# A change to a kernel

A Trainium2 kernel in raw Bass. Each change is traced through the code before it is run; then its result is given, and at the end why.

## The inputs

The reference program's inputs, by name, type and shape:

~~~text
L0_attn_x: float32 [8, 512, 128]
L0_attn_Wg: float32 [128, 128]
L0_attn_bg: float32 [128]
L0_attn_Wi: float32 [128, 128]
L0_attn_bi: float32 [128]
L0_attn_A: float32 [128]
L0_attn_Bp: float32 [128]
L0_attn_Cp: float32 [128]
L0_attn_Dp: float32 [128]
L0_attn_gamma: float32 [128]
L0_attn_beta: float32 [128]
L0_attn_Wfg: float32 [128, 128]
L0_attn_bfg: float32 [128]
L0_attn_Wfu: float32 [128, 128]
L0_attn_bfu: float32 [128]
L0_attn_Wfd: float32 [128, 128]
L0_attn_bfd: float32 [128]
L0_attn_Wo: float32 [128, 128]
L0_attn_bo: float32 [128]
L0_ffn_Wg: float32 [128, 12]
L0_ffn_Wup: float32 [12, 128, 512]
L0_ffn_bup: float32 [12, 512]
L0_ffn_Wdown: float32 [12, 512, 128]
L0_ffn_bdown: float32 [12, 128]
~~~

## The kernel

This version passes the check below. Parts that the changes do not touch are left out, as marked.

~~~python
from contextlib import ExitStack
import concourse.bass as bass
from concourse import mybir
F32 = mybir.dt.float32
BF16 = mybir.dt.bfloat16
U32 = mybir.dt.uint32
I32 = mybir.dt.int32
ALU = mybir.AluOpType
ACT = mybir.ActivationFunctionType
AX = mybir.AxisListType
P = 128
D = 128
HID = 512
C = HID // P
E = 12
EX = E + 1
K = 3
T = 4096
NH = 2
NT = T // P // NH
NQ = NT // 4
NTL = (K * NT * P + E * (P - 1)) // P
NG = (NTL + 3) // 4
CAP = NT * P + P
# ... lines 25 to 31 stand in the diff
RSQRT_SEED = float(0x5F3759DF)
COUNTS = "worked out on the chip from counts of at most a half's tokens"
NPH = 4
TILES = [(n, n % 2, k) for n in range(NPH) for k in range(NTL)]
# ... lines 36 to 78 stand in the diff
        return NG * n + k // 4 + 1
    if k == NTL - 1 and n + 1 < NPH:
        return NG * (n + 1)
    return None
def ring():
    used, last, n = {}, {}, 0
# ... lines 85 to 95 left out
        for step in SLOTS["P"][i]:
# ... lines 97 to 101 left out
class Tick:
    def __init__(self, sem):
        self.sem, self.n = sem, 0
    def on(self, i):
        i.then_inc(self.sem, 1)
        self.n += 1
        return self.n
def macaron_kernel(nc, a, out):
    with ExitStack() as ctx:
        def sb(name, shape, dt=F32):
            return ctx.enter_context(nc.sbuf_tensor(name, shape, dt))
        def sem(name):
            return ctx.enter_context(nc.semaphore(name))
        psum = [ctx.enter_context(nc.psum_tensor(f"ps{i}", [P, 512], F32)) for i in range(8)]
        HB, YB = psum[0:2], psum[2:4]
        xs = [nc.dram_tensor(f"xs{h}", [ROWS, DX[h]], F32, kind="Internal").ap() for h in range(NH)]
        ys = [nc.dram_tensor(f"ys{h}", [NTL * P, D], F32, kind="Internal").ap() for h in range(NH)]
        yk = nc.dram_tensor("yk", [K * NT * P, D], F32, kind="Internal").ap()
        WU = [sb(f"WU{i}", [P, HID]) for i in range(NW)]
        WD = sb("WD", [P, E, HID])
        BU = sb("BU", [P, E * C])
        BD = sb("BD", [P, E * D])
        X = sb("X", [P, NH * NT, D])
        XN = [sb(f"XN{h}", [P, NT, DX[h]]) for h in range(NH)]
# ... lines 126 to 133 left out
        ioei, ioe = sb("ioei", [P, EX], I32), sb("ioe", [P, EX])
        capi, cap = sb("capi", [P, EX], I32), sb("cap", [P, EX])
        ioci, ioc = sb("ioci", [P, NT], I32), sb("ioc", [P, NT])
        iotli, iotl = sb("iotli", [P, NTL], I32), sb("iotl", [P, NTL])
        toki = sb("toki", [P, NT], I32)
        gl = sb("gl", [P, 1])
        one = sb("one", [P, EX])
        pad = sb("pad", [P, DX[1]])
# ... lines 142 to 146 left out
        st6 = [sb(f"st6{c}", [P, 4, 6]) for c in range(NQ)]
        mv = [sb(f"mv{c}", [P, 4, 2]) for c in range(NQ)]
        v1, nr, na, nb = ([sb(f"{n}{c}", [P, 4]) for c in range(NQ)] for n in ("v1", "nr", "na", "nb"))
        IX = [sb(f"IX{c}", [P, 4, 8], U32) for c in range(NQ)]
        WHO = [sb(f"WHO{c}", [P, 4, K]) for c in range(NQ)]
        OH4 = sb("OH4", [P, NQ, K, 4, E], BF16)
        OH = [OH4[:, c] for c in range(NQ)]
        M = [sb(f"M{c}", [P, 4, E], BF16) for c in range(NQ)]
        SLF4, SLD4 = sb("SLF4", [P, NQ, K, 4]), sb("SLD4", [P, NQ, K, 4])
        tk4 = sb("tk4", [P, NQ, K, 4, E])
        SY = [sb(f"SY{h}", [P, NQ, K, 4], U32) for h in range(NH)]
        M01, SL2, tk = sb("M01", [P, 4, E]), sb("SL2", [P, 4, E]), sb("tk", [P, K, 4, E])
        V = [sb(f"V{h}", [P, NT, 8]) for h in range(NH)]
        dV, eV = sb("dV", [P, NT, K]), sb("eV", [P, NT, K])
        sV, rV = sb("sV", [P, NT]), sb("rV", [P, NT])
        WK = [sb(f"WK{h}", [P, NT, K]) for h in range(NH)]
# ... lines 163 to 169 stand in the diff
        eP = [sb(f"eP{n}", [1, E], U32) for n in range(NPH)]
        xl = [sb(f"xl{i}", [P, 4, DX[1]]) for i in range(NXL)]
        xT = [sb(f"xT{i}", [P, 512]) for i in range(2)]
        hT = [sb(f"hT{i}", [P, HID]) for i in range(3)]
        Ys = [sb(f"Ys{i}", [P, 4, D]) for i in range(NYS)]
        eq, dk = sb("eq", [P, 4, 2]), sb("dk", [P, 4])
        row = [sb(f"row{i}", [P, 4], U32) for i in range(NROW)]
        YG = sb("YG", [P, NT, K, D])
        s_x = [sem(f"s_x{i}") for i in range(NH * NQ)]
        s_wg, s_v, s_bur, s_bor, s_b3, s_wdn, s_bd = (sem(n) for n in (
            "s_wg", "s_v", "s_bur", "s_bor", "s_b3", "s_wdn", "s_bd"))
# ... lines 181 to 188 stand in the diff
        s_xl = [sem(f"s_xl{i}") for i in range(NXL)]
# ... lines 190 to 198 stand in the diff
        s_fy = [sem(f"s_fy{q}") for q in range(NQ)]
        xv = a["x"].rearrange("b s d -> (b s) d").rearrange("(t p) d -> p t d", p=P)
        ov = out.rearrange("b s d -> (b s) d").rearrange("(t p) d -> p t d", p=P)
        wup = a["ffn_Wup"].rearrange("e p n -> (e p) n")
# ... lines 203 to 215 left out
        def table(e, t, g, top):
            return nc.values_load_multi_w_load_instructions(
                t[0:1, 4 * g:4 * g + size(g)], engines=(e.engine,), min_val=0, max_val=top,
                skip_runtime_bounds_check_because=COUNTS)[1]
# ... lines 220 to 226 stand in the diff
            e.dma_start(wgate[:], a["ffn_Wg"]).then_inc(s_wg, 16)
            for q in range(1, NQ):
                load_x(q)
            e.dma_start(bur[:], a["ffn_bup"].rearrange("e (c d) -> (e c) d", d=P)).then_inc(s_bur, 16)
# ... lines 231 to 243 left out
            for h in range(NH):
                e.dma_start(xs[h][E * CAP:ROWS, :], pad[:, 0:DX[h]]).then_inc(s_pad[h], 16)
# ... lines 246 to 248 left out
            def load_w(i):
                n, h, k = TILES[i]
                if k % 4 == 0:
                    e.wait_ge(s_tab, n + 1)
                    for j, v in enumerate(table(e, eD[n], k // 4, D * (E - 1))):
                        w_at[j] = v
                if i >= NW:
                    e.wait_ge(s_up, i - NW + 1)
                e.dma_start(WU[i % NW][:], wup[bass.ds(w_at[k % 4], P), :]).then_inc(s_w[i % NW], 16)
            def load_rows(m):
                n, g = m // NG, m % NG
                h = n % 2
                e.wait_ge(s_tab, n + 1)
                at = table(e, eR[n], g, ROWS - P)
                e.wait_ge(s_sc[h], 16 * K * NT * (n // 2 + 1))
                e.wait_ge(s_pad[h], 16 * (1 + E * (n // 2 + 1)))
                if m >= NXL:
                    e.wait_ge(s_xp, m - NXL + 1)
                if m >= 3 * NG + NXL:
# ... lines 268 to 319 stand in the diff
                e.wait_ge(s_cb[q], 3)
                for k in range(K):
                    src = yk.rearrange("(k t p) d -> k p t d", k=K, p=P)[k]
                    e.dma_start(YG[:, 4 * q:4 * q + 4, k, :], src[:, 4 * q:4 * q + 4, :]).then_inc(s_fy[q], 16)
            e.wait_ge(s_fin, 4)
# ... lines 325 to 327 left out
            e.wait_ge(s_fin, 5)
# ... lines 329 to 331 left out
            e.wait_ge(s_fin, 6)
            store(7)
            e.wait_ge(s_out, 16 * NH * NQ)
        @block.gpsimd
        def _(e):
# ... lines 337 to 345 left out
            e.iota(toki[:], [[P, NT]], base=0, channel_multiplier=1).then_inc(s_iota, 1)
# ... lines 347 to 352 left out
            def scatter_x(h, q, p):
                r = 4 * (2 * p + h) + q
                e.wait_ge(s_xn, r + 1)
                e.wait_ge(s_sx, r + 1)
                if p:
                    e.wait_ge(s_xp, NG * (h + 1))
                for j in range(4):
                    for k in range(K):
                        e.indirect_dma_start(
# ... lines 362 to 379 stand in the diff
                e.wait_ge(s_Y, i + 1)
                e.wait_ge(s_row, g + 1)
                e.indirect_dma_start(
                    yk, bass.IndirectOffsetOnAxis(row[g % NROW][:, k % 4:k % 4 + 1], 0),
                    Ys[(3 * NG + g) % NYS][:, k % 4, :], None,
                    bounds_check=K * NT * P - 1, oob_is_err=False).then_inc(s_yk[(3 * NG + g) % NYS], 16)
            for i in range(-1, 3 * NTL):
                for kind, h, q, p in SLOTS["G"][i]:
                    if kind == "K":
# ... lines 389 to 398 stand in the diff
            wd_at = {}
            def bank(step, u=0):
                b, before = USED[step][u]
                if before:
# ... lines 403 to 408 left out
            def side(step):
                kind, h, q, p = step
                r, c = 4 * (2 * p + h) + q + 1, 4 * h + q + 1
                xrq = [XN[h][:, 4 * q + j, 0:D] for j in range(4)]
                if kind == "T":
                    e.wait_ge(s_xn, r)
                    turn4(bank(step), xrq).then_inc(s_tp, 1)
                elif kind == "L":
                    e.wait_ge(s_te, r)
# ... lines 418 to 420 left out
                    i.then_inc(s_lg, 1)
                elif kind == "K":
                    e.wait_ge(s_m, r)
# ... lines 424 to 461 left out
            def turn_x(m):
                n, g = m // NG, m % NG
                ps = bank(("X", m, 0, 0))
                e.wait_ge(s_xl[m % NXL], landed(m))
                for j in range(size(g)):
                    i = e.transpose(ps[:, j * P:(j + 1) * P], xl[m % NXL][:, j, 0:D], ident[:])
                i.then_inc(s_xp, 1)
                e.wait_ge(s_tab, n + 1)
                for j, v in enumerate(table(e, eW[n], g, HID * (E - 1))):
                    wd_at[(m, j)] = v
            def up(i):
                n, h, k = TILES[i]
                m, j = NG * n + k // 4, k % 4
                e.wait_ge(s_w[i % NW], 16 * (i // NW + 1))
                e.wait_ge(s_xh, m + 1)
                if i >= 2:
                    e.wait_ge(s_h, i - 1)
                for c in range(C):
                    x = e.matmul(HB[i % 2][:, c * P:(c + 1) * P], WU[i % NW][:, c * P:(c + 1) * P],
                                 xT[m % 2][:, j * P:(j + 1) * P], start=True, stop=True)
                x.then_inc(s_up, 1)
            def down(i):
                n, h, k = TILES[i]
                r = wd_at.pop((NG * n + k // 4, k % 4))
                e.wait_ge(s_h, i + 1)
                if i >= 2:
                    e.wait_ge(s_Y, i - 1)
                for c in range(C):
                    x = e.matmul(YB[i % 2][:, 0:D], hT[i % 3][:, c * P:(c + 1) * P], WDf[:, bass.ds(r + c * P, P)],
                                 start=(c == 0), stop=(c == C - 1))
                x.then_inc(s_dn, 1)
            e.wait_ge(s_id, 1)
            e.wait_ge(s_bur, 16)
            e.transpose(bank(("B", 0, 0, 0))[:, 0:E * C], bur[:], ident[0:E * C, 0:E * C]).then_inc(s_but, 1)
            e.wait_ge(s_lt, 1)
            e.wait_ge(s_wg, 16)
            for step in SLOTS["P"][-1]:
                side(step)
            turn_x(0)
# ... lines 501 to 516 stand in the diff
                e.matmul(psum[4 + x][:], ident[:], X[:, 4 * g:4 * g + 4, :].rearrange("p t d -> p (t d)"),
                         start=True, stop=False)
                for k in range(K):
# ... lines 520 to 524 left out
        def _(e):
            b_at = {}
            def side(step):
                kind, h, q, p = step
                r, c = 4 * (2 * p + h) + q + 1, 4 * h + q + 1
                xrq = [XN[h][:, 4 * q + j, 0:D] for j in range(4)]
                ps = [psum[b] for b, _ in USED.get(step, [])]
                if kind == "T":
                    e.wait_ge(s_tp, r)
                    e.activation(sT[q][:], ps[0][:], ACT.Copy).then_inc(s_te, 1)
                elif kind == "G":
                    e.wait_ge(s_l1, c)
                    e.wait_ge(s_sc[h], 16 * K * NT)
                    for j in range(4):
# ... lines 539 to 544 stand in the diff
                elif kind in ("A2", "A5"):
                    e.wait_ge(*((s_g2, c) if kind == "A2" else (s_g5, c)))
                    half, whole = (bgh, vec["bg"]) if kind == "A2" else (bfgh, vec["bfg"])
                    e.wait_ge(s_ac, 1)
                    e.activation(tg[q][:], ps[0][:], ACT.Tanh, bias=half[:, 0:1], scale=0.5)
                    e.activation(ag[q][:], ps[0][:], ACT.Identity, bias=whole[:, 0:1]).then_inc(
                        s_a2 if kind == "A2" else s_a5, 1)
                elif kind == "A3":
                    e.wait_ge(s_l3, c)
                    for j in range(4):
                        i = e.activation(xrq[j], ps[0][:, j * P:(j + 1) * P], ACT.Identity, bias=na[q][:, j:j + 1],
                                         scale=nr[q][:, j:j + 1])
                    i.then_inc(s_n3, 1)
# ... lines 558 to 561 left out
                elif kind == "A6":
                    e.wait_ge(s_p6, c)
                    e.activation(sT[q][:], ps[0][:], ACT.Identity, bias=vec["bfd"][:, 0:1], scale=0.5).then_inc(s_e6, 1)
                elif kind == "Z":
                    n = 2 * p + h
                    e.wait_ge(s_dV, n + 1)
                    e.activation(eV[:], dV[:], ACT.Exp).then_inc(s_eV, 1)
                    e.activation(gl[:], gl[:], ACT.Gelu)
            def turn_x(m):
                n, g = m // NG, m % NG
                w = size(g) * P
                e.wait_ge(s_tab, n + 1)
                for j, v in enumerate(table(e, eB[n], g, C * (E - 1))):
                    b_at[(m, j)] = v
                e.wait_ge(s_xp, m + 1)
                if m >= 2:
                    n2, g2 = (m - 2) // NG, (m - 2) % NG
                    e.wait_ge(s_up, NTL * n2 + 4 * g2 + size(g2))
                e.activation(xT[m % 2][:, 0:w], psum[USED[("X", m, 0, 0)][0][0]][:, 0:w], ACT.Copy).then_inc(s_xh, 1)
            def gelu(i):
# ... lines 582 to 586 left out
                for c in range(C):
                    x = e.activation(hT[i % 3][:, c * P:(c + 1) * P], HB[i % 2][:, c * P:(c + 1) * P], ACT.Gelu,
                                     bias=BU[:, bass.ds(b + c, 1)])
                x.then_inc(s_h, 1)
            e.wait_ge(s_but, 1)
            e.activation(BU[:], psum[USED[("B", 0, 0, 0)][0][0]][:, 0:E * C], ACT.Copy).then_inc(s_bu, 1)
            for step in SLOTS["A"][-1]:
                side(step)
            turn_x(0)
# ... lines 596 to 601 stand in the diff
                    side(step)
            for x, q in enumerate((0, 2)):
                e.wait_ge(s_fy[q], 16 * K)
# ... lines 605 to 609 left out
            for x, q in enumerate((0, 2)):
                g = NQ + q
                e.wait_ge(s_fp, x + 1)
                e.activation(X[:, 4 * g:4 * g + 4, :].rearrange("p t d -> p (t d)"), psum[4 + x][:], ACT.Copy
                             ).then_inc(s_fe, 1)
        @block.vector
# ... lines 616 to 625 stand in the diff
                dv.on(i)
                e.wait_ge(s_dv, dv.n)
                dv.on(e.tensor_scalar(v1[q][:], mv[q][:, :, 1], eps, None, ALU.add))
                e.wait_ge(s_dv, dv.n)
                dv.on(e.tensor_scalar(nr[q][:].bitcast(I32), v1[q][:].bitcast(I32), -0.5, RSQRT_SEED, ALU.mult, ALU.add))
                e.wait_ge(s_dv, dv.n)
                dv.on(e.tensor_tensor(na[q][:], v1[q][:], nr[q][:], ALU.mult))
                for n in range(3):
                    e.wait_ge(s_dv, dv.n)
                    dv.on(e.scalar_tensor_tensor(nb[q][:], na[q][:], -0.5, nr[q][:], ALU.mult, ALU.mult))
                    e.wait_ge(s_dv, dv.n)
                    if n < 2:
# ... lines 638 to 659 stand in the diff
                g = 4 * h + q
                xq = [X[:, 4 * g + j, :] for j in range(4)]
                ps = [psum[b] for b, _ in USED.get(step, [])]
                who = XN[1][:, 4 * q:4 * q + 4, D:D + K] if h else WHO[q][:]
                if kind == "N":
                    if p == 0:
# ... lines 666 to 676 stand in the diff
                    e.wait_ge(s_lg, r)
                    if p:
                        e.wait_ge(s_sc[h], 16 * K * NT)
# ... lines 680 to 697 left out
                    e.tensor_tensor(M[q][:], M01[:], OH[q][:, 2, :, :], ALU.add).then_inc(s_m, 1)
                elif kind == "K":
                    ct = ps[0]
                    before = cap[:, 0:E] if q == 0 else RC[h][:, (q - 1) % 2, :]
                    e.wait_ge(s_ct, r)
                    if p:
                        e.wait_ge(s_sc[h], 16 * K * NT)
# ... lines 705 to 709 left out
                    dv.on(e.tensor_tensor(
                        tk[:, :, :, :].rearrange("p k t e -> p k (t e)"),
                        OH[q][:, :, :, :].rearrange("p k t e -> p k (t e)"),
                        SL2[:, :, :].rearrange("p t e -> p (t e)").rearrange("p (o n) -> p o n", o=1).to_broadcast(
                            [P, K, 4 * E]), ALU.mult))
                    e.wait_ge(s_dv, dv.n)
# ... lines 716 to 726 stand in the diff
                    e.wait_ge(s_a2, c)
                    e.scalar_tensor_tensor(ag[q][:], i2[:], vec["bi"][:, 0:1], ag[q][:], ALU.add, ALU.mult).then_inc(s_c1, 1)
                    e.wait_ge(s_c1, c)
                    dv.on(e.scalar_tensor_tensor(tg[q][:], tg[q][:], 1.0, ag[q][:], ALU.add, ALU.mult))
                elif kind == "C2":
                    e.wait_ge(s_dv, dv.n)
                    dv.on(e.tensor_tensor_scan(sT[q][:], vec["A"][:, 0:1].to_broadcast([P, 512]), tg[q][:], 0.0,
                                               ALU.mult, ALU.add))
                    dv.on(e.tensor_scalar(ag[q][:], tg[q][:], cD[:, 0:1], None, ALU.mult))
                    e.wait_ge(s_dv, dv.n)
                    e.scalar_tensor_tensor(sT[q][:], sT[q][:], cB[:, 0:1], ag[q][:], ALU.mult, ALU.add).then_inc(s_c2, 1)
# ... lines 738 to 745 stand in the diff
                    e.wait_ge(s_a5, c)
                    dv.on(e.scalar_tensor_tensor(ag[q][:], i5[:], vec["bfu"][:, 0:1], ag[q][:], ALU.add, ALU.mult))
                    e.wait_ge(s_dv, dv.n)
                    e.scalar_tensor_tensor(tg[q][:], tg[q][:], 1.0, ag[q][:], ALU.add, ALU.mult).then_inc(s_u5, 1)
                elif kind == "A7":
# ... lines 751 to 820 stand in the diff
                if n == 3:
                    e.wait_ge(s_xl[m % NXL], landed(m))
                    dv.on(e.tensor_tensor(
                        eq[:, 0:k, :], xl[m % NXL][:, 0:k, D + 1:D + K],
                        EF[n][:, 4 * g:4 * g + k].rearrange("p (j o) -> p j o", o=1).to_broadcast([P, k, 2]), ALU.is_equal))
                    e.wait_ge(s_dv, dv.n)
                    dv.on(e.scalar_tensor_tensor(dk[:, 0:k], eq[:, 0:k, 1], 2.0, eq[:, 0:k, 0], ALU.mult, ALU.add))
                    e.wait_ge(s_dv, dv.n)
                    if g >= NROW:
                        e.wait_ge(*stored(m - NROW))
                    e.scalar_tensor_tensor(row[g % NROW][:, 0:k], dk[:, 0:k], float(NT * P), xl[m % NXL][:, 0:k, DX[1] - 1],
                                           ALU.mult, ALU.add).then_inc(s_row, 1)
                for j, v in enumerate(table(e, eD[n], g, D * (E - 1))):
                    bd_at[(m, j)] = v
            def bias_down(i):
                n, h, k = TILES[i]
                e.wait_ge(s_dn, i + 1)
                m = NG * n + k // 4
                if k % 4 == 0 and m >= NYS:
                    e.wait_ge(*stored(m - NYS))
                e.tensor_tensor(Ys[m % NYS][:, k % 4, :], YB[i % 2][:, 0:D], BD[:, bass.ds(bd_at.pop((m, k % 4)), D)],
                                ALU.add).then_inc(s_Y, 1)
# ... lines 843 to 847 left out
            e.memset(pad[:, DX[1] - 1:DX[1]], OUTSIDE).then_inc(s_cst, 1)
# ... lines 849 to 855 left out
            for n in range(3):
                e.tensor_copy(bob[n][:], bor[n][:]).then_inc(s_bp, 1)
                e.wait_ge(s_bp, 2 * n + 1)
                if n < 2:
                    e.tensor_tensor(bor[n + 1][:], bor[n][:], bob[n][:], ALU.subtract).then_inc(s_bp, 1)
# ... lines 861 to 866 left out
            e.tensor_scalar(cD[:], vec["Dp"][:], 0.5, None, ALU.mult)
            dv.on(e.tensor_tensor(bc[:], vec["Bp"][:], vec["Cp"][:], ALU.mult))
            e.wait_ge(s_dv, dv.n)
# ... lines 870 to 879 stand in the diff
            for q in (1, 3):
                g = NQ + q
                e.wait_ge(s_fy[q], 16 * K)
                for k in range(K):
                    for j in range(4):
# ... lines 885 to 888 left out
                        if k == K - 1 and j == 3:
                            i.then_inc(s_fin, 1)
# ... lines 891 to 911 left out
~~~

## The check

Each version is built for the chip and then run in the instruction-level simulator with its race detector on. The run must end, and the outputs must be finite and agree with the reference within bounds. A version can fail by a data race, a semaphore race, a deadlock, NaN or inf, wrong values, a read of memory that it has not written, or a refusal by the build. The simulator fills memory that was never written with NaN and refuses most reads of bytes that still belong to an earlier tile.

## Change 1, to the kernel above

~~~diff
--- before.py
+++ after.py
@@ -25,7 +25,7 @@
 ROWS = E * CAP + P
 DX = (D, D + 4)
 OUTSIDE = 1.0e5
-NW = 4
+NW = 6
 NXL = 3
 NYS = 6
 NROW = 7
@@ -36,43 +36,57 @@
 NI = len(TILES)
 def size(g):
     return min(4, NTL - 4 * g)
-FIRST = [("V", "N", 0), ("PA", "T", 0), ("V", "N", 1), ("PV", "L", 0), ("PA", "T", 1), ("PVG", "K", 0), ("V", "N", 2),
-         ("PV", "L", 1), ("PA", "T", 2), ("PVG", "K", 1), ("V", "N", 3), ("PV", "L", 2), ("PA", "T", 3),
+FIRST = [("VA", "N", 0), ("PA", "T", 0), ("VA", "N", 1), ("PV", "L", 0), ("PA", "T", 1), ("PVG", "K", 0), ("VA", "N", 2),
+         ("PV", "L", 1), ("PA", "T", 2), ("PVG", "K", 1), ("VA", "N", 3), ("PV", "L", 2), ("PA", "T", 3),
          ("PVG", "K", 2), ("PV", "L", 3), ("PVG", "K", 3)]
-ROUTE = [("V", "N", 0), ("PA", "T", 1), ("PV", "L", 3), ("PVG", "K", 5)]
-CHAIN = [("G", "Y", 0), ("V", "G0", 0), ("V", "G1", 1), ("V", "G2", 2), ("V", "S1", 3), ("A", "G", 4), ("PA", "A1", 5),
-         ("PA", "A2", 6), ("V", "C1", 7), ("V", "C2", 8), ("P", "A3", 9), ("V", "S3", 9), ("A", "A3", 10),
-         ("PA", "A4", 11), ("PA", "A5", 12), ("V", "U5", 13), ("PA", "A6", 14), ("PV", "A7", 15), ("V", "N", 16),
-         ("PA", "T", 18), ("PV", "L", 19), ("PVG", "K", 21)]
-CHAIN_AT = (9, 16, 23, 30)
-TABLE_AT = (42, 53, 53)
-FINAL_AT = (14, 28, 42)
+ROUTE = [("V", "N", 0), ("V", "N'", 1), ("A", "N", 2), ("PA", "T", 3), ("PV", "L", 4), ("PVG", "K", 6)]
+ROUTE_AT = (2, 9, 16, 23)
+CHAIN = [("V", "G0", -4), ("V", "G1", -3), ("V", "G2", -1), ("V", "G3", 0), ("V", "S1", 1), ("A", "G", 2), ("PA", "A1", 3),
+         ("PA", "A2", 4), ("V", "C1", 5), ("V", "C2", 6), ("P", "A3", 7), ("V", "S3", 7), ("V", "S3'", 8), ("A", "A3", 9),
+         ("PA", "A4", 10), ("PA", "A5", 11), ("V", "U5", 12), ("PA", "A6", 13), ("PV", "A7", 14), ("V", "N", 15),
+         ("V", "N'", 16), ("A", "N", 17), ("PA", "T", 18), ("PV", "L", 19), ("PVG", "K", 20)]
+CHAIN_AT = (14, 20, 26, 32)
+TABLES = [("V", "Z0", 0), ("A", "Z", 1), ("V", "Z1", 1), ("V", "Z2", 2), ("V", "Z3", 3), ("V", "Z4", 4)]
+TABLES_AT = (30, 53, 53)
+FINAL_AT = tuple(10 + (17 * t) // 4 for t in range(NT))
 def schedule():
-    slots = {x: {i: [] for i in range(-1, NI + 3)} for x in "PAVGS"}
+    slots = {x: {i: [] for i in range(-1, NI)} for x in "PAVGS"}
     def put(engines, i, kind, h, q, p):
         for x in engines:
             slots[x][i].append((kind, h, q, p))
+    def tables(i, h, p):
+        for engines, kind, at in TABLES:
+            put(engines, i + at, kind, h, 0, p)
+        for x in range(E // 2):
+            put("S", min(i + 1 + x, NTL * (2 * p + h) - 4), "P", h, x, p)
     for engines, kind, q in FIRST:
         put(engines, -1, kind, 0, q, 0)
-    put("VAS", -1, "Z", 0, 0, 0)
+        if kind == "N":
+            put("V", -1, "N'", 0, q, 0)
+    for engines, kind, _ in TABLES:
+        put(engines, -1, kind, 0, 0, 0)
+    for x in range(E // 2):
+        put("S", -1, "P", 0, x, 0)
     for q in range(NQ):
         for engines, kind, at in ROUTE:
-            put(engines, 4 + 9 * q + at, kind, 1, q, 0)
-    put("VAS", TABLE_AT[0], "Z", 1, 0, 0)
+            put(engines, ROUTE_AT[q] + at, kind, 1, q, 0)
+    tables(TABLES_AT[0], 1, 0)
     for n in (1, 2):
         h = n - 1
         for q in range(NQ):
-            put("G", NTL * n + 4, "Y", h, q, 0)
-            for engines, kind, at in CHAIN[1:]:
+            put("G", NTL * n, "Y", h, q, 0)
+        for q in range(NQ):
+            for engines, kind, at in CHAIN:
                 put(engines, NTL * n + CHAIN_AT[q] + at, kind, h, q, 1)
-        put("VAS", NTL * n + TABLE_AT[n], "Z", h, 0, 1)
-    for q in range(NQ):
-        at = NTL * 3 + FINAL_AT[q] if q < 3 else NI + 2
-        for k in range(K):
-            put("V", at, f"F{k}", 0, q, 1)
+        tables(NTL * n + TABLES_AT[n], h, 1)
+    for t in range(NT):
+        put("V", NTL * 3 + min(FINAL_AT[t], NTL - 1), f"F{t % 4}", 0, t // 4, 1)
     return slots
 SLOTS = schedule()
 RING = {"T": 1, "L": 1, "K": 1, "A1": 1, "A2": 2, "A3": 1, "A4": 1, "A5": 2, "A6": 1, "A7": 1}
+def downs(i):
+    k = TILES[i][2]
+    return [i - 2, i - 1, i] if k == NTL - 1 else [i - 2] if k >= 2 else []
 def next_group(i):
     n, _, k = TILES[i]
     if k % 4 == 0 and k // 4 + 1 < NG:
@@ -163,7 +177,7 @@
         SX = [sb(f"SX{h}", [P, K, NT], U32) for h in range(NH)]
         RC = [sb(f"RC{h}", [P, 2, E]) for h in range(NH)]
         cnt, nte, end, base, dlt = (sb(n, [P, EX]) for n in ("cnt", "nte", "end", "base", "dlt"))
-        gt, ge = sb("gt", [P, E, NT]), sb("ge", [P, NTL, EX])
+        gt, ge, stp = sb("gt", [P, E, NT]), sb("ge", [P, NTL, E]), sb("stp", [P, E])
         ei, RF, RR = sb("ei", [P, NTL]), sb("RF", [1, NTL]), sb("RR", [1, NTL])
         EF = [sb(f"EF{n}", [P, NTL]) for n in range(NPH)]
         eB, eD, eW, eR = ([sb(f"{x}{n}", [1, NTL], U32) for n in range(NPH)] for x in ("eB", "eD", "eW", "eR"))
@@ -181,8 +195,8 @@
         s_dv, s_pool = sem("s_dv"), sem("s_pool")
         s_iota, s_id, s_lt, s_cst, s_bp, s_ac, s_but, s_bu = (sem(n) for n in (
             "s_iota", "s_id", "s_lt", "s_cst", "s_bp", "s_ac", "s_but", "s_bu"))
-        s_xn, s_tp, s_te, s_lg, s_m, s_ct, s_sx, s_tab, s_dV, s_eV, s_sy = (sem(n) for n in (
-            "s_xn", "s_tp", "s_te", "s_lg", "s_m", "s_ct", "s_sx", "s_tab", "s_dV", "s_eV", "s_sy"))
+        s_xn, s_tp, s_te, s_lg, s_m, s_ct, s_sx, s_tab, s_dV, s_eV, s_sy, s_ep = (sem(n) for n in (
+            "s_xn", "s_tp", "s_te", "s_lg", "s_m", "s_ct", "s_sx", "s_tab", "s_dV", "s_eV", "s_sy", "s_ep"))
         s_sc = [sem(f"s_sc{h}") for h in range(NH)]
         s_pad = [sem(f"s_pad{h}") for h in range(NH)]
         s_w = [sem(f"s_w{i}") for i in range(NW)]
@@ -190,9 +204,10 @@
         s_xp, s_xh, s_row, s_up, s_h, s_dn, s_Y = (sem(n) for n in (
             "s_xp", "s_xh", "s_row", "s_up", "s_h", "s_dn", "s_Y"))
         s_ys, s_yk = ([sem(f"{n}{i}") for i in range(NYS)] for n in ("s_ys", "s_yk"))
-        s_yg, s_cb = ([sem(f"{n}{q}") for q in range(NQ)] for n in ("s_yg", "s_cb"))
-        s_l1, s_n1, s_t1, s_e1, s_g2, s_i2, s_a2, s_c1, s_c2, s_t3, s_l3, s_n3 = (sem(n) for n in (
-            "s_l1", "s_n1", "s_t1", "s_e1", "s_g2", "s_i2", "s_a2", "s_c1", "s_c2", "s_t3", "s_l3", "s_n3"))
+        s_yg = [sem(f"s_yg{t}") for t in range(NT)]
+        s_cb = [sem(f"s_cb{q}") for q in range(NQ)]
+        s_l1, s_l2, s_n1, s_t1, s_e1, s_g2, s_i2, s_a2, s_c1, s_c2, s_t3, s_l3, s_n3 = (sem(n) for n in (
+            "s_l1", "s_l2", "s_n1", "s_t1", "s_e1", "s_g2", "s_i2", "s_a2", "s_c1", "s_c2", "s_t3", "s_l3", "s_n3"))
         s_t4, s_e4, s_g5, s_i5, s_a5, s_u5, s_p6, s_e6, s_p7, s_X = (sem(n) for n in (
             "s_t4", "s_e4", "s_g5", "s_i5", "s_a5", "s_u5", "s_p6", "s_e6", "s_p7", "s_X"))
         s_fin, s_out, s_fs, s_fp, s_fe = (sem(n) for n in ("s_fin", "s_out", "s_fs", "s_fp", "s_fe"))
@@ -220,7 +235,7 @@
         block = ctx.enter_context(nc.Block())
         @block.sync
         def _(e):
-            w_at = {}
+            w_at, pad_at = {}, {}
             def load_x(q):
                 e.dma_start(X[:, 4 * q:4 * q + 4, :], xv[:, 4 * q:4 * q + 4, :]).then_inc(s_x[q], 16)
             load_x(0)
@@ -268,52 +283,51 @@
                     e.wait_ge(s_row, g - NXL + 1)
                 for j in range(size(g)):
                     e.dma_start(xl[m % NXL][:, j, 0:DX[h]], xs[h][bass.ds(at[j], P), :]).then_inc(s_xl[m % NXL], 16)
-            def pads(h, p):
+            def pads(h, x, p):
                 n = 2 * p + h
-                e.wait_ge(s_tab, n + 1)
-                _, at = nc.values_load_multi_w_load_instructions(
-                    eP[n][0:1, :], engines=(e.engine,), min_val=0, max_val=E * CAP - P,
-                    skip_runtime_bounds_check_because=COUNTS)
+                if x % 2 == 0:
+                    e.wait_ge(s_ep, n + 1)
+                    _, at = nc.values_load_multi_w_load_instructions(
+                        eP[n][0:1, 2 * x:2 * x + 4], engines=(e.engine,), min_val=0, max_val=E * CAP - P,
+                        skip_runtime_bounds_check_because=COUNTS)
+                    for j in range(4):
+                        pad_at[j] = at[j]
                 if p:
                     e.wait_ge(s_xp, NG * (h + 1))
-                for x in range(E):
-                    e.dma_start(xs[h][bass.ds(at[x], P), :], pad[:, 0:DX[h]]).then_inc(s_pad[h], 16)
+                for j in (0, 1):
+                    e.dma_start(xs[h][bass.ds(pad_at[2 * (x % 2) + j], P), :], pad[:, 0:DX[h]]).then_inc(s_pad[h], 16)
             def store_y(m):
                 n, g = m // NG, m % NG
                 if n == 2 and g == 0:
-                    for q in range(NQ):
-                        e.wait_ge(s_yg[q], 16 * 4 * K)
+                    for t in range(NT):
+                        e.wait_ge(s_yg[t], 16 * K)
                 e.wait_ge(s_Y, NTL * n + 4 * g + size(g))
                 e.dma_start(ys[n % 2].rearrange("(j p) d -> p j d", p=P)[:, 4 * g:4 * g + size(g), :],
                             Ys[m % NYS][:, 0:size(g), :]).then_inc(s_ys[m % NYS], 16)
             def store(g):
                 e.dma_start(ov[:, 4 * g:4 * g + 4, :], X[:, 4 * g:4 * g + 4, :]).then_inc(s_out, 16)
-            pads(0, 0)
-            load_w(0)
-            load_w(1)
+            for step in SLOTS["S"][-1]:
+                pads(*step[1:])
+            for i in range(4):
+                load_w(i)
             load_rows(0)
             load_rows(1)
             for i, (n, h, k) in enumerate(TILES):
-                for kind, sh, q, p in SLOTS["S"][i]:
-                    if kind == "Z":
-                        pads(sh, p)
-                if n == 3 and k in FINAL_AT and k != FINAL_AT[0]:
-                    q = FINAL_AT.index(k)
-                    e.wait_ge(s_fin, q)
-                    store(q - 1)
+                for step in SLOTS["S"][i]:
+                    pads(*step[1:])
+                for q in range(1, NQ):
+                    if n == 3 and k == FINAL_AT[4 * q]:
+                        e.wait_ge(s_fin, q)
+                        store(q - 1)
                 m = NG * n + k // 4
                 if k % 4 == 0 and k // 4 + 2 < NG:
                     load_rows(m + 2)
+                if i + 4 < NI:
+                    load_w(i + 4)
+                if n < 3 and k % 4 == 2 and 1 <= k // 4 < NG - 1:
+                    store_y(m - 1)
                 if n + 1 < NPH and k in (NTL - 3, NTL - 2):
                     load_rows(NG * (n + 1) + k - (NTL - 3))
-                if i + 2 < NI:
-                    load_w(i + 2)
-                if 3 <= i < 3 * NTL + 3:
-                    n3, h3, k3 = TILES[i - 3]
-                    if k3 % 4 == 3 or k3 == NTL - 1:
-                        store_y(NG * n3 + k3 // 4)
-            e.wait_ge(s_fin, 3)
-            store(2)
             for m in range(4 * NG - NYS, 4 * NG):
                 e.wait_ge(*stored(m))
             for q in range(NQ):
@@ -362,18 +376,17 @@
                             xs[h], bass.IndirectOffsetOnAxis(SX[h][:, k, 4 * q + j:4 * q + j + 1], 0),
                             XN[h][:, 4 * q + j, :], None, bounds_check=E * CAP - 1, oob_is_err=False
                         ).then_inc(s_sc[h], 16)
-            def gather_y(n, t):
+            def gather_y(n, t, k):
                 h, q = n % 2, t // 4
-                if t == 0:
+                if t == 0 and k == 0:
                     e.wait_ge(s_sy, n + 1)
                     for m in range(NG * (n + 1) - NYS, NG * (n + 1)):
                         e.wait_ge(*stored(m))
-                if n and t % 4 == 0:
+                if n and t % 4 == 0 and k == 0:
                     e.wait_ge(s_cb[q], n)
-                for k in range(K):
-                    e.indirect_dma_start(
-                        YG[:, t, k, :], None, ys[h], bass.IndirectOffsetOnAxis(SY[h][:, q, k, t % 4:t % 4 + 1], 0),
-                        bounds_check=NTL * P - 1, oob_is_err=False).then_inc(s_yg[q], 16)
+                e.indirect_dma_start(
+                    YG[:, t, k, :], None, ys[h], bass.IndirectOffsetOnAxis(SY[h][:, q, k, t % 4:t % 4 + 1], 0),
+                    bounds_check=NTL * P - 1, oob_is_err=False).then_inc(s_yg[t], 16)
             def scatter_y(i):
                 n, h, k = TILES[i]
                 g = k // 4
@@ -389,10 +402,14 @@
                         scatter_x(h, q, p)
                     elif kind == "Y":
                         for t in range(4 * q, 4 * q + 4):
-                            gather_y(h, t)
+                            for k in range(K):
+                                gather_y(h, t, k)
             for x in range(NTL):
-                for t in range((x * 6) // 17, min(NT, (x * 6 + 6) // 17)):
-                    gather_y(2, t)
+                if x < K * NT:
+                    gather_y(2, x // K, x % K)
+                if x >= 3:
+                    scatter_y(3 * NTL + x - 3)
+            for x in range(NTL - 3, NTL):
                 scatter_y(3 * NTL + x)
         @block.tensor
         def _(e):
@@ -501,16 +518,14 @@
             e.wait_ge(s_b3, 48)
             e.wait_ge(s_wdn, 16 * E)
             e.wait_ge(s_v, 16 * (len(vec) + len(wat)))
-            for i in range(NI + 2):
-                if i < NI:
-                    up(i)
-                if i >= 2:
-                    down(i - 2)
-                if i < NI:
-                    if next_group(i) is not None:
-                        turn_x(next_group(i))
-                    for step in SLOTS["P"][i]:
-                        side(step)
+            for i in range(NI):
+                up(i)
+                for x in downs(i):
+                    down(x)
+                if next_group(i) is not None:
+                    turn_x(next_group(i))
+                for step in SLOTS["P"][i]:
+                    side(step)
             for x, q in enumerate((0, 2)):
                 g = NQ + q
                 e.wait_ge(*drained(LAST[x]))
@@ -539,6 +554,14 @@
                         i = e.activation(xrq[j], X[:, 16 * h + 4 * q + j, :], ACT.Identity, bias=na[q][:, j:j + 1],
                                          scale=nr[q][:, j:j + 1])
                     i.then_inc(s_n1, 1)
+                elif kind == "N":
+                    e.wait_ge(s_l2, r)
+                    if p:
+                        e.wait_ge(s_sc[h], 16 * K * NT)
+                    for j in range(4):
+                        i = e.activation(xrq[j], X[:, 16 * h + 4 * q + j, :], ACT.Identity, bias=na[q][:, j:j + 1],
+                                         scale=nr[q][:, j:j + 1])
+                    i.then_inc(s_xn, 1)
                 elif kind == "A1":
                     e.wait_ge(s_t1, c)
                     e.activation(sT[q][:], ps[0][:], ACT.Copy).then_inc(s_e1, 1)
@@ -596,6 +619,12 @@
             e.wait_ge(s_bu, 1)
             for i in range(NI):
                 gelu(i)
+                n, h, k = TILES[i]
+                if k == NTL - 1 and n < 3:
+                    for g in (NG - 2, NG - 1):
+                        e.wait_ge(s_Y, NTL * n + 4 * g + size(g))
+                        e.dma_start(ys[n % 2].rearrange("(j p) d -> p j d", p=P)[:, 4 * g:4 * g + size(g), :],
+                                    Ys[(NG * n + g) % NYS][:, 0:size(g), :]).then_inc(s_ys[(NG * n + g) % NYS], 16)
                 if next_group(i) is not None:
                     turn_x(next_group(i))
                 for step in SLOTS["A"][i]:
@@ -616,10 +645,9 @@
         def _(e):
             dv = Tick(s_dv)
             bd_at = {}
-            def stats(q, src, eps):
-                for j in range(4):
-                    i = e.bn_stats(st6[q][:, j, :], src[j])
-                dv.on(i)
+            def stat(q, j, src):
+                dv.on(e.bn_stats(st6[q][:, j, :], src))
+            def norm(q, eps, s):
                 e.wait_ge(s_dv, dv.n)
                 for j in range(4):
                     i = e.bn_aggr(mv[q][:, j, :], st6[q][:, j, :])
@@ -638,22 +666,19 @@
                         dv.on(e.scalar_tensor_tensor(na[q][:], nb[q][:], 1.5, na[q][:], ALU.add, ALU.mult))
                     dv.on(e.scalar_tensor_tensor(nr[q][:], nb[q][:], 1.5, nr[q][:], ALU.add, ALU.mult))
                 e.wait_ge(s_dv, dv.n)
-            def combine(n, q, k):
-                h = n % 2
-                g = 4 * h + q
-                if k == 0:
-                    e.wait_ge(s_yg[q], 16 * 4 * K * (n + 1))
-                e.wait_ge(s_dv, dv.n)
-                for j in range(4):
-                    i = e.scalar_tensor_tensor(X[:, 4 * g + j, :], YG[:, 4 * q + j, k, :], WK[h][:, 4 * q + j, k:k + 1],
-                                               X[:, 4 * g + j, :], ALU.mult, ALU.add)
-                    if j < 3:
+                e.scalar_tensor_tensor(na[q][:], mv[q][:, :, 0], -1.0, nr[q][:], ALU.mult, ALU.mult).then_inc(s, 1)
+            def combine(n, t):
+                h, q = n % 2, t // 4
+                x = X[:, NT * h + t, :]
+                e.wait_ge(s_yg[t], 16 * K * (n + 1))
+                for k in range(K):
+                    i = e.scalar_tensor_tensor(x, YG[:, t, k, :], WK[h][:, t, k:k + 1], x, ALU.mult, ALU.add)
+                    if k == K - 1 and t % 4 == 3:
+                        i.then_inc(s_cb[q], 1)
+                        e.wait_ge(s_cb[q], n + 1)
+                    else:
                         dv.on(i)
-                i.then_inc(s_cb[q] if k == K - 1 else s_dv, 1)
-                if k == K - 1:
-                    e.wait_ge(s_cb[q], n + 1)
-                else:
-                    dv.n += 1
+                        e.wait_ge(s_dv, dv.n)
             def side(step):
                 kind, h, q, p = step
                 r, c = 4 * (2 * p + h) + q + 1, 4 * h + q + 1
@@ -666,11 +691,10 @@
                         e.wait_ge(s_x[g], 16)
                     else:
                         e.wait_ge(s_X, c)
-                    stats(q, xq, 1e-5)
-                    for j in range(4):
-                        i = e.tensor_scalar(XN[h][:, 4 * q + j, 0:D], xq[j], mv[q][:, j, 0:1], nr[q][:, j:j + 1],
-                                            ALU.subtract, ALU.mult)
-                    i.then_inc(s_xn, 1)
+                    for j in range(4):
+                        stat(q, j, xq[j])
+                elif kind == "N'":
+                    norm(q, 1e-5, s_l2)
                 elif kind == "L":
                     lg = ps[0]
                     v = V[h][:, 4 * q:4 * q + 4, :]
@@ -716,11 +740,12 @@
                     dv.on(e.tensor_reduce(SLF4[:, q], tk[:], AX.X, ALU.add))
                     e.wait_ge(s_dv, dv.n)
                     e.tensor_copy(SX[h][:, :, 4 * q:4 * q + 4], SLF4[:, q]).then_inc(s_sx, 1)
-                elif kind in ("G0", "G1", "G2"):
-                    combine(h, q, int(kind[1]))
+                elif kind in ("G0", "G1", "G2", "G3"):
+                    j = int(kind[1])
+                    combine(h, 4 * q + j)
+                    stat(q, j, xq[j])
                 elif kind == "S1":
-                    stats(q, xq, 1e-5)
-                    e.scalar_tensor_tensor(na[q][:], mv[q][:, :, 0], -1.0, nr[q][:], ALU.mult, ALU.mult).then_inc(s_l1, 1)
+                    norm(q, 1e-5, s_l1)
                 elif kind == "C1":
                     i2 = psum[USED[("A2", h, q, p)][1][0]]
                     e.wait_ge(s_i2, c)
@@ -738,8 +763,10 @@
                 elif kind == "S3":
                     t3 = psum[USED[("A3", h, q, p)][0][0]]
                     e.wait_ge(s_t3, c)
-                    stats(q, [t3[:, j * P:(j + 1) * P] for j in range(4)], 1e-3)
-                    e.scalar_tensor_tensor(na[q][:], mv[q][:, :, 0], -1.0, nr[q][:], ALU.mult, ALU.mult).then_inc(s_l3, 1)
+                    for j in range(4):
+                        stat(q, j, t3[:, j * P:(j + 1) * P])
+                elif kind == "S3'":
+                    norm(q, 1e-3, s_l3)
                 elif kind == "U5":
                     i5 = psum[USED[("A5", h, q, p)][1][0]]
                     e.wait_ge(s_i5, c)
@@ -751,70 +778,71 @@
                     e.wait_ge(s_p7, c)
                     x4 = X[:, 4 * g:4 * g + 4, :]
                     e.tensor_tensor(x4, x4, ps[0][:, :].rearrange("p (t d) -> p t d", d=D), ALU.add).then_inc(s_X, 1)
-                elif kind == "Z":
-                    tail(h, p)
-                elif kind in ("F0", "F1", "F2"):
-                    combine(2, q, int(kind[1]))
-                    if kind == "F2":
+                elif kind in ("F0", "F1", "F2", "F3"):
+                    combine(2, 4 * q + int(kind[1]))
+                    if kind == "F3":
                         e.tensor_copy(gl[:], one[:, 0:1]).then_inc(s_fin, 1)
-            def tail(h, p):
+                else:
+                    tables(kind, h, p)
+            def tables(kind, h, p):
                 n = 2 * p + h
-                last = RC[h][:, (NQ - 1) % 2, :]
                 e.wait_ge(s_dv, dv.n)
-                e.tensor_tensor(dV[:], V[h][:, :, 0:K], V[h][:, :, 0:1].to_broadcast([P, NT, K]), ALU.subtract
-                                ).then_inc(s_dV, 1)
-                dv.on(e.tensor_tensor(cnt[:, 0:E], last, cap[:, 0:E], ALU.subtract))
-                e.wait_ge(s_dv, dv.n)
-                e.tensor_copy(eP[n][:], last[0:1, :])
-                dv.on(e.tensor_tensor(
-                    gt[:], cnt[:, 0:E].rearrange("p (e o) -> p e o", o=1).to_broadcast([P, E, NT]),
-                    ioc[:, :].rearrange("p (o t) -> p o t", o=1).to_broadcast([P, E, NT]), ALU.is_gt))
-                e.wait_ge(s_dv, dv.n)
-                dv.on(e.tensor_reduce(nte[:, 0:E], gt[:], AX.X, ALU.add))
-                e.wait_ge(s_dv, dv.n)
-                dv.on(e.tensor_tensor_scan(end[:], one[:], nte[:], 0.0, ALU.mult, ALU.add))
-                e.wait_ge(s_dv, dv.n)
-                dv.on(e.tensor_tensor(base[:], end[:], nte[:], ALU.subtract))
-                dv.on(e.tensor_tensor(
-                    ge[:, :, 0:E], iotl[:, :].rearrange("p (i o) -> p i o", o=1).to_broadcast([P, NTL, E]),
-                    end[:, 0:E].rearrange("p (o e) -> p o e", o=1).to_broadcast([P, NTL, E]), ALU.is_ge))
-                e.wait_ge(s_dv, dv.n - 1)
-                dv.on(e.scalar_tensor_tensor(dlt[:], base[:], float(P), cap[:], ALU.mult, ALU.subtract))
-                e.wait_ge(s_dv, dv.n)
-                dv.on(e.tensor_reduce(EF[n][:], ge[:, :, 0:E], AX.X, ALU.add))
-                e.wait_ge(s_dv, dv.n)
-                dv.on(e.tensor_scalar(ei[:], EF[n][:], float(E - 1), None, ALU.min))
-                dv.on(e.tensor_tensor(
-                    ge[0:1], EF[n][0:1, :].rearrange("p (i o) -> p i o", o=1).to_broadcast([1, NTL, EX]),
-                    ioe[0:1, :].rearrange("p (o e) -> p o e", o=1).to_broadcast([1, NTL, EX]), ALU.is_equal))
-                e.wait_ge(s_dv, dv.n)
-                dv.on(e.tensor_tensor(
-                    ge[0:1], ge[0:1], dlt[0:1, :].rearrange("p (o e) -> p o e", o=1).to_broadcast([1, NTL, EX]), ALU.mult))
-                e.tensor_scalar(eB[n][:], ei[0:1, :], float(C), None, ALU.mult)
-                e.tensor_scalar(eD[n][:], ei[0:1, :], float(D), None, ALU.mult)
-                e.tensor_scalar(eW[n][:], ei[0:1, :], float(HID), None, ALU.mult)
-                e.wait_ge(s_dv, dv.n)
-                dv.on(e.tensor_reduce(RF[:], ge[0:1], AX.X, ALU.add))
-                e.wait_ge(s_dv, dv.n)
-                dv.on(e.scalar_tensor_tensor(RR[:], iotl[0:1, :], float(P), RF[:], ALU.mult, ALU.subtract))
-                e.wait_ge(s_dv, dv.n)
-                e.tensor_scalar(eR[n][:], RR[:], float(E * CAP), None, ALU.min).then_inc(s_tab, 1)
-                if n < 3:
+                if kind == "Z0":
+                    last = RC[h][:, (NQ - 1) % 2, :]
+                    e.tensor_tensor(dV[:], V[h][:, :, 0:K], V[h][:, :, 0:1].to_broadcast([P, NT, K]), ALU.subtract
+                                    ).then_inc(s_dV, 1)
+                    dv.on(e.tensor_tensor(cnt[:, 0:E], last, cap[:, 0:E], ALU.subtract))
+                    e.wait_ge(s_dv, dv.n)
+                    e.tensor_copy(eP[n][:], last[0:1, :]).then_inc(s_ep, 1)
                     dv.on(e.tensor_tensor(
-                        tk4[:].rearrange("p q k t e -> p (q k t) e"), OH4[:].rearrange("p q k t e -> p (q k t) e"),
-                        dlt[:, 0:E].rearrange("p (o e) -> p o e", o=1).to_broadcast([P, NQ * K * 4, E]), ALU.mult))
-                    e.wait_ge(s_dv, dv.n)
-                    dv.on(e.tensor_reduce(SLD4[:], tk4[:], AX.X, ALU.add))
-                    e.wait_ge(s_dv, dv.n)
-                    e.tensor_tensor(SY[h][:], SLF4[:], SLD4[:], ALU.add).then_inc(s_sy, 1)
-                e.wait_ge(s_eV, n + 1)
-                dv.on(e.tensor_reduce(sV[:], eV[:], AX.X, ALU.add))
-                e.wait_ge(s_dv, dv.n)
-                dv.on(e.reciprocal(rV[:], sV[:]))
-                e.wait_ge(s_dv, dv.n)
-                dv.on(e.scalar_tensor_tensor(
-                    WK[h][:], eV[:], 0.5, rV[:, :].rearrange("p (t o) -> p t o", o=1).to_broadcast([P, NT, K]),
-                    ALU.mult, ALU.mult))
+                        gt[:], cnt[:, 0:E].rearrange("p (e o) -> p e o", o=1).to_broadcast([P, E, NT]),
+                        ioc[:, :].rearrange("p (o t) -> p o t", o=1).to_broadcast([P, E, NT]), ALU.is_gt))
+                    e.wait_ge(s_dv, dv.n)
+                    dv.on(e.tensor_reduce(nte[:, 0:E], gt[:], AX.X, ALU.add))
+                    e.wait_ge(s_dv, dv.n)
+                    dv.on(e.tensor_tensor_scan(end[:], one[:], nte[:], 0.0, ALU.mult, ALU.add))
+                    e.wait_ge(s_dv, dv.n)
+                    dv.on(e.tensor_tensor(base[:], end[:], nte[:], ALU.subtract))
+                    e.wait_ge(s_dv, dv.n)
+                    dv.on(e.scalar_tensor_tensor(dlt[:], base[:], float(P), cap[:], ALU.mult, ALU.subtract))
+                    e.wait_ge(s_dv, dv.n)
+                    dv.on(e.tensor_tensor(stp[:], dlt[:, 1:EX], dlt[:, 0:E], ALU.subtract))
+                elif kind == "Z1":
+                    dv.on(e.tensor_tensor(
+                        ge[:], iotl[:, :].rearrange("p (i o) -> p i o", o=1).to_broadcast([P, NTL, E]),
+                        end[:, 0:E].rearrange("p (o e) -> p o e", o=1).to_broadcast([P, NTL, E]), ALU.is_ge))
+                    e.wait_ge(s_dv, dv.n)
+                    dv.on(e.tensor_reduce(EF[n][:], ge[:], AX.X, ALU.add))
+                elif kind == "Z2":
+                    dv.on(e.tensor_tensor(
+                        ge[0:1], ge[0:1], stp[0:1, :].rearrange("p (o e) -> p o e", o=1).to_broadcast([1, NTL, E]), ALU.mult))
+                    dv.on(e.tensor_scalar(ei[:], EF[n][:], float(E - 1), None, ALU.min))
+                    e.wait_ge(s_dv, dv.n - 1)
+                    dv.on(e.tensor_reduce(RF[:], ge[0:1], AX.X, ALU.add))
+                elif kind == "Z3":
+                    dv.on(e.scalar_tensor_tensor(RR[:], iotl[0:1, :], float(P), RF[:], ALU.mult, ALU.subtract))
+                    e.tensor_scalar(eB[n][:], ei[0:1, :], float(C), None, ALU.mult)
+                    e.tensor_scalar(eD[n][:], ei[0:1, :], float(D), None, ALU.mult)
+                    e.tensor_scalar(eW[n][:], ei[0:1, :], float(HID), None, ALU.mult)
+                    e.wait_ge(s_dv, dv.n)
+                    e.tensor_scalar(eR[n][:], RR[:], float(E * CAP), None, ALU.min).then_inc(s_tab, 1)
+                elif kind == "Z4":
+                    if n < 3:
+                        dv.on(e.tensor_tensor(
+                            tk4[:].rearrange("p q k t e -> p (q k t) e"), OH4[:].rearrange("p q k t e -> p (q k t) e"),
+                            dlt[:, 0:E].rearrange("p (o e) -> p o e", o=1).to_broadcast([P, NQ * K * 4, E]), ALU.mult))
+                        e.wait_ge(s_dv, dv.n)
+                        dv.on(e.tensor_reduce(SLD4[:], tk4[:], AX.X, ALU.add))
+                        e.wait_ge(s_dv, dv.n)
+                        e.tensor_tensor(SY[h][:], SLF4[:], SLD4[:], ALU.add).then_inc(s_sy, 1)
+                    e.wait_ge(s_eV, n + 1)
+                    dv.on(e.tensor_reduce(sV[:], eV[:], AX.X, ALU.add))
+                    e.wait_ge(s_dv, dv.n)
+                    dv.on(e.reciprocal(rV[:], sV[:]))
+                    e.wait_ge(s_dv, dv.n)
+                    dv.on(e.scalar_tensor_tensor(
+                        WK[h][:], eV[:], 0.5, rV[:, :].rearrange("p (t o) -> p t o", o=1).to_broadcast([P, NT, K]),
+                        ALU.mult, ALU.mult))
             def turn_x(m):
                 n, g = m // NG, m % NG
                 k = size(g)
@@ -870,10 +898,10 @@
             e.tensor_scalar(cB[:], bc[:], 0.5, None, ALU.mult).then_inc(s_ac, 1)
             e.wait_ge(s_bd, 16)
             turn_x(0)
-            for i in range(NI + 3):
-                if 2 <= i < NI + 2:
-                    bias_down(i - 2)
-                if i < NI and next_group(i) is not None:
+            for i in range(NI):
+                for x in downs(i):
+                    bias_down(x)
+                if next_group(i) is not None:
                     turn_x(next_group(i))
                 for step in SLOTS["V"][i]:
                     side(step)
~~~

### Trace

1. Hunks in order.
- `NW` 4 to 6: two more `WU` buffers, and `s_w` gets six semaphores.
- Schedule: `ROUTE`, `CHAIN`, `TABLES`, `FINAL_AT`, `tables`; slots end at `NI-1`; new `downs`.
- `ge` narrowed to `E`, new `stp`.
- `s_ep` added; `s_yg` is now one per t; `s_l2` added.
- SP: `pad_at`, `pads(h, x, p)` in pairs, `store_y` moved, the output store condition, and the tail `e.wait_ge(s_fin, 3)` / `store(2)` removed.
- Pool: `gather_y(n, t, k)`, interleaved with `scatter_y` at a lag of 3.
- PE: loop of `NI` trips with `downs(i)`.
- ACT: kind "N" writes `XN`, and it stores the last two `ys` groups.
- DVE: `stat`/`norm`, `combine` by t, `tables` in parts Z0 to Z4, loop of `NI` trips.

2. Constants. NT = 4096/128/2 = 16 and NQ = 4. NTL = (6144 + 1524)//128 = 7668//128 = 59. NG = 15, size(14) = 3, NI = 236.

3. `load_w(i+4)` waits `s_up >= i+4-6+1 = i-1`, so the tile that last used the buffer (i-2) has been multiplied. Four loads come before the loop, and trip 0 issues load 4. `WU` grows by 4 KiB per partition; the total cannot be formed from the printed lines.

4. `downs`: k = 0 and 1 give nothing, k = 2 gives tile 0, k = 58 gives tiles 56, 57 and 58. `down(58)` waits `s_h` 59, from `gelu(58)`, which ACT issues before its new stores. PE and DVE walk the same list, so `YB` and `s_dn` counts agree. Does ACT hang on `s_Y >= 59n+59`? DVE's downs at k = 58 come before its sides at that slot and need nothing of ACT after `gelu(58)`. It closes.

5. `ys` stores. SP's `k % 4 == 2 and 1 <= k // 4 < NG - 1` gives k//4 = 1..13, so groups 0..12; ACT stores groups 13 and 14. All 15 are covered. Two queues share `s_ys` slots 1, 2, 4 and 5, but `bias_down` waits `stored(m - NYS)` before refilling a slot, so successive increments of one slot are ordered. For n = 2, ACT's writes to `ys[0]` follow, through that chain, SP's waits on `s_yg[t]`.

6. Gathers. `s_yg[t]` gains 48 per round. Round n waits `s_cb[q] >= n`, which follows the combine's own wait of 48n, so no increment of a later round can meet an earlier wait. In phase 3, gather t is issued by x = 3t+2, after `scatter_y` of tile 3t-2, which DVE adds at slot 3t; DVE waits at slot 10+4.25t or 58. For t = 15: x = 47, wait at slot 58. No cycle.

7. Tables. The new `RF` is the sum of `ge*stp`, which is dlt[EF] - dlt[0]. base[0] is 0; `cap`'s fill is left out, but `max_val=E * CAP - P` fits cap[e] = e*CAP, giving dlt[0] = 0. Then `RR` matches the old value. Z1 needs `end`, and Z2 needs `ge` and `stp`: each part begins with `e.wait_ge(s_dv, dv.n)`. In Z2, `dv.n - 1` covers the product before `RF` reads it. `stp` is written in Z0 before use. OH4 and SLF4 survive until Z4: the last K of phase 1 is at offset 32+20 = 52, and Z4 is at 57.

8. `pads`. x = 0, 2, 4 load columns 0:4, 4:8, 8:12, and x odd uses the upper pair. All 12 pads are issued, so `16 * (1 + E * ...)` stays right. For phase 1 the slots are 113, then 114, before `load_rows` of the next phase at k = 56. `eP` is signalled by `s_ep` on its own copy.

9. Norm moved to ACT. `norm` writes `na` and signals `s_l2`; DVE had waited for `nr`'s tick first. ACT's "N" waits `s_l2 >= r`, then `XN` is signalled by `s_xn`. Could the next `norm(q)` overwrite `na` during ACT's read? The L step of the same q waits on `s_lg`, which depends on T and so on `s_xn`; it comes earlier on DVE than the next norm of that q. It closes. In-place `combine` waits after every k, and `stat` comes after that wait.

10. Output stores. `FINAL_AT = tuple(10 + (17 * t) // 4 ...)` is uncapped; only `put` applies `min(FINAL_AT[t], NTL - 1)`. SP tests `k == FINAL_AT[4 * q]`:
- q = 1: 10 + 68//4 = 27, reached, `store(0)`.
- q = 2: 10 + 136//4 = 44, reached, `store(1)`.
- q = 3: 10 + 204//4 = 61. k runs 0..58, so the test is never true and `store(2)` is not issued.

11. Is `store(2)` made up elsewhere? The removed tail `e.wait_ge(s_fin, 3)` / `store(2)` was its old place: there the loop excluded FINAL_AT[0] and gave only store(0) and store(1). The end waits `e.wait_ge(s_out, 16 * NH * NQ)` = 128, which is eight stores of 16. Lines 325 to 327 and 329 to 331 are left out but unchanged. With stores 0, 1, 2 and 7 explicit, they have to account for groups 3 to 6, which fits the waits on `s_fin` 4 and 5 around them. So the new count is seven stores, `s_out` = 112 < 128. The Trainium skill's DMA page says a completed DMA raises its semaphore by 16; no other printed line raises `s_out`.

12. Effect. SP reaches its last wait with 112 and nothing left to issue, so it waits for ever. Had that wait been met, output group 2 would still be unwritten; the hang precedes any comparison. The DVE side is fine: t = 8..11 run at slots 44, 48, 52 and 56, so `s_fin` does reach 3 and onward, but nobody stores.

13. Weighing. The places in steps 3 to 9 close, apart from the unformable space total and the unseen `cap` fill. The missing store follows from integers and holds on every schedule. The forecast is a hang at SP's final `s_out` wait.

Verdict before the run: it deadlocks (chance of passing: 4 in 100).

### Result

The version deadlocked.

~~~text
DeadlockException: Deadlock detected!
simulate(): machine quiescent with 5 timeline(s) still parked — deadlock:
  Core 0: SP is stuck at I-27912 (UnconditionalBranch, just after kernel.py:308): s_out (Sem213) is 112 and must be >= 128. Everything found on this core that adds to it has run; SP I-4566 (DMACopy, kernel.py:308) is the last in program order.
  Core 0: PE is stuck at I-27920 (EventSemaphore, just after kernel.py:536): barrier_Pool_Activation_PE_DVE_SP_release (Sem97) is 0 and must be >= 1. PL I-27927 (EventSemaphore) would add 4, but comes 1 instruction after I-27926, where PL is stuck.
  Core 0: PL is stuck at I-27926 (EventSemaphore, just after kernel.py:395): barrier_Pool_Activation_PE_DVE_SP_gather (Sem96) is 3 and must be >= 4. SP I-27923 (Drain, just after kernel.py:308) would add 1, but comes 1 instruction after I-27912, where SP is stuck.
  Core 0: ACT is stuck at I-27918 (EventSemaphore, just after kernel.py:642): barrier_Pool_Activation_PE_DVE_SP_release (Sem97) is 0 and must be >= 1. PL I-27927 (EventSemaphore) would add 4, but comes 1 instruction after I-27926, where PL is stuck.
  Core 0: DVE is stuck at I-27922 (EventSemaphore, just after kernel.py:915): barrier_Pool_Activation_PE_DVE_SP_release (Sem97) is 0 and must be >= 1. PL I-27927 (EventSemaphore) would add 4, but comes 1 instruction after I-27926, where PL is stuck.
~~~

## Trying a fix

Step 10 found it: the uncapped entry 61 of `FINAL_AT` never equals a `k`, so `store(2)` is lost and `s_out` stops at 112 of 128; the four barrier waits follow SP. Capping the tuple itself gives `put` and SP one slot, 58.

~~~diff
--- before.py
+++ after.py
@@ -49,5 +49,5 @@
 TABLES = [("V", "Z0", 0), ("A", "Z", 1), ("V", "Z1", 1), ("V", "Z2", 2), ("V", "Z3", 3), ("V", "Z4", 4)]
 TABLES_AT = (30, 53, 53)
-FINAL_AT = tuple(10 + (17 * t) // 4 for t in range(NT))
+FINAL_AT = tuple(min(10 + (17 * t) // 4, NTL - 1) for t in range(NT))
 def schedule():
     slots = {x: {i: [] for i in range(-1, NI)} for x in "PAVGS"}
~~~

At k = 58 of the last phase SP now waits for `s_fin` 3 and issues `store(2)`, which brings `s_out` to 128. DVE raises that count at slot 56, and all `load_w` and `load_rows` calls precede this wait, so no cycle opens. DVE slots stay unchanged, since `put` already capped them. The first run ended before any comparison of outputs, so wrong values hidden by the hang are the main remaining risk. Chance of passing: 91 in 100.

The patched version passed the check.

The pass confirms that the missing store was the only thing holding the check; the patched version was not run on a chip. The patch cures the fault: `store(2)` is now issued in the loop, behind its wait on `s_fin` 3. It keeps the whole change and gives up no part of it. SP's test, `k == FINAL_AT[4 * q]`, was another place to mend, with the same minimum. The clip in `put` is now redundant.

## Why change 1 failed

The deciding rule is arithmetic from the code: a final wait for a count needs every transfer that the count stands for to be issued, and an equality test against a slot past the loop's end never issues one. The DMA page gives the increment per transfer.

Before the change, the tail `e.wait_ge(s_fin, 3)` / `store(2)` lay outside the loop, so SP issued that store without testing any slot.

A chip would be harmed too (not run): the same wait stays unmet and X group 2 never reaches the output.

The trace in hindsight. The forecast of a hang was right, and its cause is the real one. Step 10 decided it, and steps 11 and 12 carried it to the final wait.

Step 7 rested on the left-out fill of `cap` (dlt[0] = 0), step 3 left the space total open, and step 11 inferred groups 3 to 6 from unprinted stores. The result bears out the count in step 11: exactly one store of 16 is missing. The pass of the patched version, which differs only in the cap on `FINAL_AT`, settles the space total and the `cap` doubt for the check.

To carry over. When a table of slot numbers loses its upper bound and one user clips it, evaluate every other user's test, at each entry that it reads, against the loop's real range, and recount the final completion wait whenever a tail store is removed.
